# A change to a kernel

A Trainium2 kernel in raw Bass. Each change is traced through the code before it is run; then its result is given, and at the end why.

## The inputs

From the reference program:

~~~python
kernel_name = 'mk_lm_tower_d2_tok_ids768_r4_55d991'
~~~

The reference program's inputs, by name, type and shape:

~~~text
x: int32 [32, 128]
mask_BS_i1_0: int32 [32, 128]
L0_tok_tok_w: float32 [30522, 192]
L0_tok_pos_w: float32 [128, 192]
L0_tok_type_w: float32 [2, 192]
L0_tok_gamma: float32 [192]
L0_tok_beta: float32 [192]
L0_attn_Wq: float32 [192, 192]
L0_attn_Wk: float32 [192, 192]
L0_attn_Wv: float32 [192, 192]
L0_ffn_phi: float32 [64, 16, 192]
L0_ffn_ln_g: float32 [64, 192]
L0_ffn_ln_b: float32 [64, 192]
L0_ffn_w1: float32 [64, 192, 384]
L0_ffn_b1: float32 [64, 384]
L0_ffn_w2: float32 [64, 384, 192]
L0_ffn_b2: float32 [64, 192]
L1_attn_w_qkv: float32 [576, 192]
L1_attn_w_proj: float32 [192, 192]
L1_attn_b_proj: float32 [192]
L1_ffn_router_w: float32 [192, 8]
L1_ffn_w1: float32 [8, 192, 768]
L1_ffn_b1: float32 [8, 768]
L1_ffn_w2: float32 [8, 768, 192]
L1_ffn_b2: float32 [8, 192]
~~~

## The kernel

This version passes the check below. Parts that the changes do not touch are left out, as marked.

~~~python
from contextlib import ExitStack
import concourse.bass as bass
from concourse import mybir
import numpy as np
F32 = mybir.dt.float32
F32R = mybir.dt.float32r
I32 = mybir.dt.int32
ALU = mybir.AluOpType
ACT = mybir.ActivationFunctionType
AX_X = mybir.AxisListType.X
ds = bass.ds
P = 128
NB = 32
D = 192
DR = D - P
GB = 4
NG = NB // GB
NE0 = 64
SP_E = 16
NS = NE0 * SP_E
NC = NS // P
# ... lines 22 to 26 left out
CAP = P * NB // NE1
# ... lines 28 to 48 left out
        last = pe.transpose(main[:, j * P:(j + 1) * P], main_of(rows, j), ident[:])
    last.then_inc(turned, 1)
    for i in range(2):
        last = pe.transpose(rest[:, i * P:(i + 1) * P], rest_of(rows, i), ident[:])
# ... lines 53 to 63 left out
        last = pe.matmul(out, w, m, start=n == 0, stop=n == len(pairs) - 1, **kw)
# ... lines 65 to 101 left out
def tower_program(nc, ins, out):
    with ExitStack() as ctx:
        al = Alloc(nc, ctx)
        T = {}
        T["ident"] = al.sb("ident", [P, P])
        T["h_wide"] = al.sb("h_all_and_logits", [P, NB, D + NE1])
# ... lines 108 to 112 left out
        T["xs"] = nc.dram_tensor("slot_sums", [NS, NB, 1 + D], F32, kind="Internal").ap()
        T["lg"] = nc.dram_tensor("slot_logits", [NB, P, NC, P], F32, kind="Internal").ap()
        T["nm_rows"] = nc.dram_tensor("token_neg_max_rows", [NB, P], F32, kind="Internal").ap()
        T["nm"] = al.sb("token_neg_max", [P, NB])
        T["ys"] = nc.dram_tensor("slot_outputs", [NS, NB, D], F32, kind="Internal").ap()
# ... lines 118 to 122 left out
        with ExitStack() as c1:
            small = ExpertLoads(Alloc(nc, c1), al, "e0", NE0, H0, T["xs"].rearrange("s b d -> (s b) d"),
                                ins["w1_0"], ins["b1_0"], ins["w2_0"], (ins["ln_g"], ins["ln_b"]))
            with ExitStack() as c2:
# ... lines 127 to 131 left out
                for n, shape in (("M", [P, 2, D]), ("Wv", [P, 2, D]),
                                 ("causal", [P, P]), ("pos0", [P, D]), ("dtype", [P, D]),
                                 ("maskf", [P, NB]), ("gamma", [P, D]), ("beta", [P, D]),
                                 ("phiT0", [P, NS]), ("phiT1", [P, NS])):
                    T[n] = a2.sb(n, shape)
                T["ids"] = a2.sb("ids", [P, NB], I32)
                T["phi_norm"] = a2.sb("phi_norm", [P, 2, SP_E])
                tower_sems = tower_phase(nc, ins, T, small)
            with ExitStack() as c3:
                early = CombineLoads(Alloc(nc, c3), al, T, ins)
                expert_phase(nc, T, "e0", small, T["ys"].rearrange("s b d -> (s b) d"), ins["b2_0"], ACT.Gelu, al,
                             then=early)
                tower_sems.free_sems()
                with ExitStack() as c4:
                    large = ExpertLoads(Alloc(nc, c4), al, "e1", NE1, H1, T["xm"], ins["w1_1"], ins["b1_1"],
                                        ins["w2_1"], slots=early.slots)
                    large.xf, large.xhi, large.xlo, large.xst = small.xf, small.xhi, small.xlo, small.xst
                    combine_phase(nc, ins, T, out_rows, early, large, al)
# ... lines 150 to 233 left out
        past(pe, self.x_taken, 2 * u)
        turn_blocks(pe, banks[0], banks[1], self.rows[u], ident, self.turned)
    def first_take(self, act, banks):
        act.wait_ge(self.small_in, 16 * 7)
        for k, c in enumerate((4 * P, 2 * P)):
            act.wait_ge(self.turned, k + 1)
            act.activation(self.xf[:, k, 0:c], banks[k][:, 0:c], ACT.Identity, bias=self.lnb[:, k, 0:1],
                           scale=self.lng[:, k, 0:1]).then_inc(self.x_taken, 1)
    def first_round(self, act):
        act.wait_ge(self.x_taken, 2)
        act.activation(self.xhi[0][:, 0, :], self.xf[:, 0, :], ACT.Copy)
        round_rest(act, self.xst[0], self.xf[:, 1, 0:2 * P]).then_inc(self.x_hi_ready, 1)
    def first_w1_hi(self, dve):
        dve.wait_ge(self.w1_in[0], 48)
        dve.tensor_copy(self.w1hi[0][:], self.w1raw[0][:]).then_inc(self.w1_hi_ready, 1)
    def first_w1_lo(self, dve):
        dve.wait_ge(self.w1_hi_ready, 1)
        dve.tensor_tensor(self.w1lo[0][:], self.w1raw[0][:], self.w1hi[0][:].bitcast(F32), ALU.subtract
                          ).then_inc(self.w1_split, 1)
    def first_split(self, dve):
        dve.wait_ge(self.x_hi_ready, 1)
        dve.tensor_tensor(self.xlo[0][:], self.xf[:, 0, :], self.xhi[0][:, 0, :].bitcast(F32), ALU.subtract)
        less_rounded(dve, self.xst[0], self.xf[:, 1, 0:2 * P]).then_inc(self.x_split, 1)
    def second_take(self, dve, banks):
        dve.wait_ge(self.small_in, 16 * 7)
        wait_apart(dve, self.x_split, 1)
        for k, c in enumerate((4 * P, 2 * P)):
            dve.wait_ge(self.turned, 2 + k + 1)
            dve.tensor_scalar(self.xf[:, k, 0:c], banks[k][:, 0:c], self.lng[:, k, 1:2], self.lnb[:, k, 1:2],
                              ALU.mult, ALU.add).then_inc(self.x_taken, 1)
    def load_first_weights(self, sp):
        self.load_small(sp)
        for u in range(2):
            self.load_w1(sp, u, u)
            self.load_w2(sp, u, u)
class CombineLoads:
    def __init__(self, sb_of, sem_of, T, ins):
        sb, sem = sb_of.sb, sem_of.sem
        self.T, self.ins = T, ins
        self.lg = [sb(f"slot_logits{u}", [P, NC, P]) for u in range(2)]
        self.nmb = [sb(f"token_neg_max_rows{u}", [P, P]) for u in range(2)]
        self.Wraw, self.R = sb("Wqkv", [P, 2, 3 * D]), sb("router", [P, 2, NE1])
        self.Whi, self.Wlo = [sb(f"Wqkv_and_router_{n}", [P, 2, 3 * D + NE1], F32R) for n in ("hi", "lo")]
        self.WpT, self.R_in, self.WpT_in = sb("WprojT_two_parts", [P, 2, 2 * P]), sem("router_in"), sem("WprojT_in")
        self.cos, self.sin = sb("rope_cos", [P, 2 * D]), sb("rope_sin", [P, 2 * D])
        self.rank, self.numbers = sb("rank", [P, NE1]), sb("token_numbers", [P, NB])
        self.cT = sb("combineT", [P, NC, P])
        self.W_in, self.tables_in, self.router_in = sem("qkv_weights_in"), sem("attn1_tables_in"), sem("rank_in")
        self.lg_in = [sem(f"slot_logits_in{u}") for u in range(2)]
        self.W_hi_ready, self.W_split = sem("W_hi_ready"), sem("W_split")
        self.C_ready, self.C_exp = sem("C_ready"), sem("C_exp")
        self.Wp = sb("Wproj_and_router_two_parts", [P, 2, D + NE1])
        self.slots = [sb(f"slot_outputs_then_w1_part{k}", [P, NC * (D + 1)]) for k in range(2)]
        self.ysb = [w[:].rearrange("p (c d) -> p c d", c=NC) for w in self.slots]
        self.ys_in, self.ones_set = [sem(f"slot_out_in{u}") for u in range(2)], sem("ones_set")
        self.ys_last_in = [sem(f"last_slots_out_in{u}") for u in range(2)]
    def load_logits(self, sp, b):
        sp.dma_start(self.lg[b % 2][:], self.T["lg"][b]).then_inc(self.lg_in[b % 2], 16)
        sp.dma_start(self.nmb[b % 2][:], self.T["nm_rows"][b, :].partition_broadcast(P)).then_inc(self.lg_in[b % 2], 16)
    def load_outputs(self, sp, b, chunks, done):
        ys = self.T["ys"][:, b, :].rearrange("(c p) d -> p c d", p=P)
        sp.dma_start(self.ysb[b % 2][:, chunks, 0:D], ys[:, chunks, :]).then_inc(done[b % 2], 16)
    def first_outputs(self, sp, stored):
        for u in range(2):
# ... lines 298 to 308 stand in the diff
        for k, rows in ((0, slice(0, P)), (1, slice(0, DR)), (1, slice(DR, P))):
            sp.dma_start(self.Wraw[rows, k, :], ins["Wqkv"][0:P] if k == 0 else ins["Wqkv"][P:D]).then_inc(self.W_in, 16)
        for u in range(3):
            sp.wait_ge(self.T["kept_stored"][u], 16 * ((NG * NC // 2 + 2 - u) // 3))
        sp.wait_ge(self.T["nm_stored"], 16)
        for b in range(2):
            self.load_logits(sp, b)
        self.first_outputs(sp, stored)
        sp.dma_start(self.cos[:], ins["cos"]).then_inc(self.tables_in, 16)
        sp.dma_start(self.sin[:], ins["sin"]).then_inc(self.tables_in, 16)
        sp.dma_start(self.Wp[:, :, 0:D], ins["Wproj"]).then_inc(self.tables_in, 16)
        sp.dma_start(self.WpT[:, 0, :], ins["WprojT"][0:P]).then_inc(self.WpT_in, 16)
        sp.dma_start(self.WpT[0:DR, 1, :], ins["WprojT"][P:D]).then_inc(self.WpT_in, 16)
        for c, rows, of in ((0, slice(0, P), slice(0, P)), (1, slice(0, DR), slice(P, D)), (1, slice(DR, P), slice(P, D))):
            sp.dma_start(self.R[rows, c, :], ins["router"][of]).then_inc(self.R_in, 16)
        sp.dma_start(self.rank[:], ins["rank"].partition_broadcast(P)).then_inc(self.router_in, 16)
        sp.dma_start(self.numbers[:], ins["numbers"]).then_inc(self.router_in, 16)
    def scalar(self, act):
        act.wait_ge(self.W_in, 48)
        act.activation(self.Whi[:, :, 0:3 * D], self.Wraw[:], ACT.Copy).then_inc(self.W_hi_ready, 1)
        act.wait_ge(self.C_ready, 1)
        act.activation(self.cT[:], self.lg[0][:], ACT.Exp).then_inc(self.C_exp, 1)
    def gpsimd(self, pool):
        for u in range(2):
            pool.memset(self.ysb[u][:, :, D:], 1.0).then_inc(self.ones_set, 1)
    def vector(self, dve):
        dve.wait_ge(self.lg_in[0], 32)
        dve.tensor_tensor(self.lg[0][:], self.lg[0][:], self.nmb[0][:].unsqueeze(1).broadcast_to([P, NC, P]), ALU.add
                          ).then_inc(self.C_ready, 1)
        dve.wait_ge(self.W_hi_ready, 1)
        dve.tensor_tensor(self.Wlo[:, :, 0:3 * D], self.Wraw[:], self.Whi[:, :, 0:3 * D].bitcast(F32), ALU.subtract
                          ).then_inc(self.W_split, 1)
def tower_phase(nc, ins, T, small):
    with ExitStack() as ctx:
        al = Alloc(nc, ctx)
        sb, sem = al.sb, lambda n: al.sem(f"tower_{n}")
        bank, ident, h, half = T["bank"], T["ident"], T["h"], T["half"]
        ids = T["ids"]
        maski, type0, type1 = sb("maski", [P, NB], I32), sb("type0", [P, D]), sb("type1", [P, D])
        WqT0, WqT1 = sb("WqT0", [P, D + DR]), sb("WqT1", [DR, D + DR])
        Mhi, Mlo = sb("M_hi", [P, 2, P], F32R), sb("M_lo", [P, 2, P], F32R)
        M_rest = sb("M_rest_hi_and_lo", [P, 2, 2 * DR], F32R)
        Wvhi, Wvlo = sb("Wv_hi", [P, 2, D], F32R), sb("Wv_lo", [P, 2, D], F32R)
        M_hi_ready, M_split, Wv_hi_ready, Wv_split = sem("M_hi_ready"), sem("M_split"), sem("Wv_hi_ready"), sem("Wv_split")
        WkT0, WkT1 = sb("WkT0", [P, D]), sb("WkT1", [DR, D])
        half16 = sb("minus_half16", [P, SP_E])
        q_repeated = sem("q_columns_repeated")
        ids_in, tables_in, qk_in, wv_in, phi_in = (sem(n) for n in (
            "ids_in", "tables_in", "qk_in", "wv_in", "phi_in"))
        gathered = [sem(f"rows_gathered{g}") for g in range(NG)]
        consts, zeroed, qk_product, M_ready = sem("pool_constants"), sem("zeroed"), sem("qk_product"), sem("M_ready")
        phi_squares, phi_powed = sem("phi_squares"), sem("phi_powed")
        phi_scaled, phi_hi_ready, phi_ready = sem("phi_scaled"), sem("phi_hi_ready"), sem("phi_ready")
        vector_steps = sem("vector_steps")
        typed, xn = sb("typed", [P, GB, D]), small.rows_wide[0]
        st6, mv = sb("ln_stats", [P, GB, 6]), sb("ln_mean_var", [P, GB, 2])
        ve, rs = sb("ln_var_eps", [P, GB]), sb("ln_rstd", [P, GB])
        evar, erstd, xn_ready = sem("emb_var_ready"), sem("emb_rstd_ready"), sem("xn_ready")
        xT_done, xT_took = sem("xT_product"), sem("xT_took")
        xT = small.xf
        xThi, xTlo = small.xhi[0], small.xlo[0]
        xTboth, xT_hi_ready, xT_split = small.xst[0], sem("xT_hi_ready"), sem("xT_split")
        qT0, qT1 = sb("qT0", [P, GB * P]), sb("qT1_two_parts", [P, GB * P])
        v = sb("v", [P, GB, D])
# ... lines 373 to 387 left out
        stage = sb("slot_stage", [P, 3, GB, 1 + D])
# ... lines 389 to 391 left out
        stored = T["sums_stored"]
# ... lines 393 to 398 left out
        nm_rows = sb("token_max_rows", [NB, P])
# ... lines 400 to 407 left out
        def run_maxes(n):
            return n // NC * (NC - 1) + n % NC
        def kept_columns(n):
            return kept[:, n // 2 % 3, :, n % 2, :]
        def each_slot(slot):
            def group(g):
                return g if 0 <= g < NG else None
            def column(n):
                return n if 0 <= n < NG * NC else None
            for t in range(NG + 3):
                for s in range(NC):
                    n = (t - 3) * NC + s + 3
                    slot(t, s, group(t), group(t - 1), group(t - 2), column(n), column(n - 1), column(n - 2),
                         group(t - 4))
        with nc.Block() as block:
            @block.sync
            def _(sp):
# ... lines 425 to 442 left out
                def slot(t, s, e, a, x, n0, n1, n2, f):
                    if n0 is not None and n0 % 2:
                        g, c = divmod(n0 - 1, NC)
# ... lines 446 to 448 left out
                    if n2 is not None:
                        g, c = divmod(n2, NC)
                        sp.wait_ge(stage_ready, n2 + 1)
                        sp.dma_start(T["xs"][c * P:(c + 1) * P, g * GB:(g + 1) * GB, :],
                                     stage[:, n2 % 3, :, :]).then_inc(stored[n2 % 3], 16)
                    if t == LAST and s == 0:
                        for g in range(NG - 3, NG):
                            sp.wait_ge(stored[g * NC % 3], 16 * (g * NC // 3 + 1))
# ... lines 457 to 510 left out
            def _(dve):
# ... lines 512 to 595 left out
                def slot_input(x, s):
# ... lines 597 to 599 left out
                    if s == 1:
                        dve.wait_ge(xrstd, x + 1)
                        past(dve, sums_done, NC * (x - 2))
                        xx = x3[x % 3]
                        for j in range(GB):
                            places = ((slice(1, 1 + D), slice(0, D)),) if j % 2 == 0 else (
                                (slice(DR, D), slice(0, P)), (slice(0, DR), slice(P, D)))
# ... lines 607 to 617 left out
                def running_max(n):
                    d, c = divmod(n, NC)
# ... lines 620 to 635 left out
                def phi_normed(k):
                    dve.wait_ge(phi_powed, k + 1)
                    phi = T[f"phiT{k}"][:].rearrange("d (n p) -> d n p", p=SP_E)
                    dve.tensor_tensor(phi, phi, T["phi_norm"][:, k:k + 1, :].broadcast_to([P, NE0, SP_E]),
# ... lines 640 to 706 left out
                dve.memset(zero[:, :, 1:2], float(NB * P)).then_inc(zeroed, 1)
# ... lines 708 to 714 left out
            def _(act):
# ... lines 716 to 735 left out
                def evict(e_before, e, a, x, s):
# ... lines 737 to 748 left out
                    if s == 3 and x is not None:
                        past(act, logits, NC * (x - 1))
                        take(x3T_done, 2 * x + 1, T["x_hi"][x % 2][:], b5, x_hi_took)
                    if s == 4 and x is not None:
                        past(act, logits, NC * (x - 1))
# ... lines 754 to 762 left out
                def exps(n):
                    act.wait_ge(col_max, n + 1)
                    past(act, turned, n - 1)
                    for j in range(GB):
                        js = slice(j * P, (j + 1) * P)
# ... lines 768 to 780 left out
                def take_sums(n):
                    act.wait_ge(sums_done, n + 1)
                    past(act, stored[n % 3], 16 * (n // 3))
                    act.activation(stage[:, n % 3, :, :].rearrange("p (k j) d -> p k j d", k=2), U,
# ... lines 785 to 811 left out
                act.activation(nm_rows[:], b5[0:NB, 0:P], ACT.Copy).then_inc(nm_rows_ready, 1)
            @block.tensor
            def _(pe):
# ... lines 815 to 847 left out
                def scores(a):
                    pe.wait_ge(q_took, 2 * a + 2)
                    for j in range(GB):
                        c = slice(j * P, (j + 1) * P)
                        last = matmuls(pe, b7[:, c], [(qT0[:, c], xT[:, 0, c]), (qT1[:, c], xT[:, 1, c])])
                    last.then_inc(score_done, 1)
                def values(a, k):
# ... lines 855 to 858 left out
                    for j in range(2):
                        js = slice((2 * k + j) * P, (2 * k + j + 1) * P)
# ... lines 861 to 870 left out
                def attend(a, k):
                    pe.wait_ge(pT_took, a + 1)
                    for j in range(2):
                        js = slice((2 * k + j) * P, (2 * k + j + 1) * P)
# ... lines 875 to 887 left out
                def turn_max(f):
                    pe.wait_ge(run_max_ready, (f + 1) * (NC - 1))
                    pe.wait_ge(xT_took, 2 * min(f + 4, NG))
                    for j in range(GB):
                        js = slice(j * P, (j + 1) * P)
                        last = pe.transpose(b5[:, js], run_max[:, f % 2, js], ident[:])
                    last.then_inc(mT_done, 1)
                def logits_of(n):
                    d, c = divmod(n, NC)
# ... lines 897 to 902 left out
                    cs = slice(c * P, (c + 1) * P)
# ... lines 904 to 907 left out
                def turn_weights(n):
                    pe.wait_ge(exped, n + 1)
                    past(pe, disp_ready, n)
                    for j in range(GB):
                        js = slice(j * P, (j + 1) * P)
                        last = pe.transpose(b1[:, js], ls[:, n % 2, js], ident[:])
                    last.then_inc(turned, 1)
                def slot_sums(n):
                    pe.wait_ge(disp_ready, n + 1)
                    past(pe, stage_ready, n)
                    for j in range(GB):
                        last = pe.matmul(U[:, j // 2, j % 2, :], disp[:, n % 2, j * P:(j + 1) * P],
                                         x3[n // NC % 3][:, j, 0:1 + D], start=True, stop=True)
# ... lines 921 to 956 left out
                pe.transpose(b5[0:NB, 0:P], T["nm"][:], ident[:]).then_inc(nm_turned, 1)
                keep_busy(pe, T, bank[:, 6, :], 6)
        return al
def past(eng, sem, value, wait=None):
# ... lines 961 to 965 left out
def expert_phase(nc, T, name, L, dst, b2, act_fn, sem_of, routed_to=None, then=None):
# ... lines 967 to 970 left out
    with ExitStack() as ctx:
# ... lines 972 to 987 left out
        stage = [sb(f"stage{u}", [P, 4, D]) for u in range(2)]
        ysum = [sb(f"ysum{u}", [P, 4, D]) for u in range(2)] if routed else stage
# ... lines 990 to 993 left out
            turned, x_taken, x_hi_ready, x_split = L.turned, L.x_taken, L.x_hi_ready, L.x_split
        hf, loaded = sb("h_full", [P, MT, 512]), sb("table_loaded", [P, 1])
        rows_in, w1_in, w2_in, small_in = L.rows_in, L.w1_in, L.w2_in, L.small_in
        b2_in, stored = [sem(f"b2_in{u}") for u in range(2)], [sem(f"stored{u}") for u in range(2)]
        w1_hi_ready, w1_split = L.w1_hi_ready, L.w1_split
        act_steps = sem("act_steps")
        w1_done, w2_done = sem("w1_product"), sem("w2_product")
        acted, y_added = sem("acted"), sem("y_added")
        if routed:
            tags = [sb(f"tags{u}", [P, 4, TAG]) for u in range(2)]
            numbers = [sb(f"token_numbers{u}", [P, 4, 1], I32) for u in range(2)]
            tags_in, gated = [sem(f"tags_in{u}") for u in range(2)], sem("gated")
        def f32(ap):
            return ap.bitcast(F32)
        def hbank(u, m):
            return bank[:, 2 + (u * MT + m) % 2, :]
        def in_quarters(n):
            return routed and isinstance(n, int) and n == n_exp - 1
        def quarter(j):
            return bank[:, 4 + j, 0:D]
        def ybank(u):
            return bank[:, 4 + 2 * u:6 + 2 * u, 0:2 * D]
        def each_pair(eng, turn):
            turn(0)
            with eng.Fori(1, turns - 2) as i:
                turn(i)
            turn(turns - 2)
            turn(turns - 1)
        with nc.Block() as block:
            @block.sync
            def _(sp):
                def load_rows(n, u):
                    if ln is not None:
                        past(sp, normed, n - 1)
                        L.load_sums(sp, n, u)
                        return
                    past(sp, turned, 2 * (n - 1))
                    L.load_rows(sp, n, u)
                def load_w1(n, u):
                    past(sp, w1_split, n - 1)
                    L.load_w1(sp, n, u)
                def load_w2(n, u):
                    past(sp, w2_done, halves * (n - 1))
                    L.load_w2(sp, n, u)
                def turn(i):
                    for u in range(2):
                        n = i * 2 + u
                        if ln is not None and (not isinstance(n, int) or n + 4 < n_exp):
                            load_rows(n + 4, u)
                        if not isinstance(n, int) or n + 3 < n_exp:
                            load_w1(n + 3, 1 - u)
                        if ln is None and (not isinstance(n, int) or n + 4 < n_exp):
                            load_rows(n + 4, u)
                        if not isinstance(n, int) or n + 2 < n_exp:
                            load_w2(n + 2, u)
                if routed:
                    load_rows(2, 0)
                load_w1(2, 0)
                if routed:
                    load_rows(3, 1)
                if not routed:
                    for k in range(3):
                        sp.wait_ge(T["sums_stored"][k], 16 * ((NG * NC + 2 - k) // 3))
                    sp.wait_ge(T["xm_filled"], 16 * NE1 * CAP // (4 * P))
# ... lines 1058 to 1063 stand in the diff
            if ln is not None:
                @block.gpsimd
                def _(pool):
                    def turn(i):
                        for u in range(2):
                            n = i * 2 + u
                            pool.wait_ge(var_ready, n + 1)
                            past(pool, normed, n - 1)
                            pool.tensor_tensor(rs[u][:], ve[u][:], half[:], ALU.pow).then_inc(rstd_ready, 1)
                    with pool.Fori(1, turns - 1) as i:
                        turn(i)
                    turn(turns - 1)
                    then.gpsimd(pool)
            if routed:
                @block.gpsimd
                def _(pool):
                    def turn(i):
                        for u in range(2):
                            n = i * 2 + u
                            for j in range(4):
                                if in_quarters(n):
                                    wait_apart(pool, gated, 2 * n + j + 1)
                                elif j % 2 == 0:
                                    wait_apart(pool, gated, 2 * n + j // 2 + 1)
                                pool.indirect_dma_start(
                                    out=routed_to,
                                    out_offset=bass.IndirectOffsetOnAxis(ap=numbers[u][:, j, :], axis=0),
                                    in_=ysum[u][:, j, :], in_offset=None, bounds_check=NB * P - 1,
                                    oob_is_err=False, compute_op=ALU.add).then_inc(stored[u], 16)
                    each_pair(pool, turn)
            @block.tensor
            def _(pe):
                def turn_rows(n, u):
                    if ln is not None:
                        pe.wait_ge(normed, n + 1)
                    else:
                        pe.wait_ge(rows_in[u], 48 * (n // 2 + 1) if isinstance(n, int) else (n - u) * 24 + 48)
                    if routed:
                        past(pe, x_split, n)
                    else:
                        past(pe, x_taken, 2 * n)
                    turn_blocks(pe, bank[:, 0, :], bank[:, 1, :], rows[u], ident, turned)
                def turn(i):
                    for u in range(2):
                        n = i * 2 + u
                        begun = 2 if routed and isinstance(n, int) and n == 0 else 0
                        pe.wait_ge(w1_split, n + 1)
                        if begun:
                            pe.wait_ge(x_hi_ready, 1)
                            for m in range(begun):
                                ms = slice(m * P, (m + 1) * P)
                                pe.matmul(hbank(u, m), w1hi[u][:, 0, ms], xhi[u][:, 0, :], start=True, stop=False)
                                pe.matmul(hbank(u, m), w1lo[u][:, 0, ms], xhi[u][:, 0, :], start=False, stop=False)
                        pe.wait_ge(x_split, n + 1)
                        for m in range(begun):
                            ms = slice(m * P, (m + 1) * P)
                            pe.matmul(hbank(u, m), w1hi[u][:, 0, ms], xlo[u][:], start=False, stop=False)
                            pe.matmul(hbank(u, m), w1hi[u][:, 1, ms], xst[u][:], start=False, stop=False)
                            pe.matmul(hbank(u, m), w1lo[u][:, 1, ms], xst[u][:], start=False, stop=True
                                      ).then_inc(w1_done, 1)
                        if begun:
                            turn_rows(1, 1)
                        for m in range(begun, MT):
                            past(pe, acted, n * MT + m - 1)
                            ms = slice(m * P, (m + 1) * P)
# ... lines 1129 to 1136 left out
                        past(pe, y_added, halves * (n if in_quarters(n) else n - 1))
                        for j in range(4):
                            js = slice(j * P, (j + 1) * P)
# ... lines 1140 to 1157 left out
            def _(act):
# ... lines 1159 to 1190 left out
                def send(n, u):
                    if routed:
                        past(act, gated, 2 * (n - 1))
                        parts = 4 if in_quarters(n) else 2
                        for k in range(parts):
                            js = slice(k * 4 // parts, (k + 1) * 4 // parts)
                            act.wait_ge(y_added, 2 * n + k + 1)
                            act.activation(stage[u][:, js, :], ysum[u][:, js, :], act_fn).then_inc(act_steps, 1)
                    else:
                        act.wait_ge(y_added, n + 1)
                        act.dma_start(dst[ds(n * 512, 512), :].rearrange("(p j) d -> p j d", j=4),
                                      stage[u][:]).then_inc(stored[u], 16)
# ... lines 1203 to 1235 left out
                if then is not None:
                    then.scalar(act)
                send(n_exp - 1, 1)
            @block.vector
            def _(dve):
# ... lines 1241 to 1273 left out
                def turn(i):
                    for u in range(2):
# ... lines 1276 to 1288 left out
                        if then is not None and isinstance(n, int) and n == n_exp - 1:
                            then.vector(dve)
                        dve.wait_ge(b2_in[u], 16 * (i + 1))
                        past(dve, stored[u], (64 if routed else 16) * i)
                        y_out = ysum[u][:].rearrange("p (a c) d -> p a c d", a=2)
                        y_in = ybank(u).rearrange("p a (c d) -> p a c d", c=2)
                        if in_quarters(n):
                            dve.wait_ge(tags_in[u], 16 * (i + 1))
                            dve.tensor_copy(numbers[u][:], tags[u][:, :, 1:2])
                            for j in range(4):
                                dve.wait_ge(w2_done, 2 * n + j + 1)
                                dve.tensor_tensor(ysum[u][:, j, :], quarter(j), b2s[u][:], ALU.add
                                                  ).then_inc(y_added, 1)
                                dve.wait_ge(act_steps, 2 * n + j + 1)
                                dve.tensor_scalar(ysum[u][:, j, :], stage[u][:, j, :], tags[u][:, j, 0:1], None, ALU.mult
                                                  ).then_inc(gated, 1)
                            continue
                        for k in range(halves):
                            part = slice(k * (2 // halves), (k + 1) * (2 // halves))
                            dve.wait_ge(w2_done, halves * n + k + 1)
                            dve.tensor_tensor(y_out[:, part], y_in[:, part], b2s[u][:].unsqueeze(1).unsqueeze(1)
                                              .broadcast_to([P, 2 // halves, 2, D]), ALU.add).then_inc(y_added, 1)
                def gate(n, u, i):
                    dve.wait_ge(tags_in[u], 16 * (i + 1))
                    dve.tensor_copy(numbers[u][:], tags[u][:, :, 1:2])
                    for k in range(2):
                        js = slice(2 * k, 2 * k + 2)
                        dve.wait_ge(act_steps, 2 * n + k + 1)
                        dve.tensor_tensor(ysum[u][:, js, :], stage[u][:, js, :],
# ... lines 1318 to 1321 left out
def combine_phase(nc, ins, T, out, early, large, sem_of):
    with ExitStack() as ctx:
# ... lines 1324 to 1326 left out
        lg, nmb, cT, Whi, Wlo = early.lg, early.nmb, early.cT, early.Whi, early.Wlo
        cos, sin, rank, numbers = early.cos, early.sin, early.rank, early.numbers
        ysb = early.ysb
        cinv = sb("row_inv", [P, 1])
        st6, mv = sb("ln45_stats", [P, 2, 6]), sb("ln45_mean_var", [P, 2, 2])
        ve, rs4, rs5 = sb("ln45_var_eps", [P, 2]), sb("ln4_rstd", [P, 1]), sb("ln5_rstd", [P, 4])
        std4, plus_half = sb("ln4_std", [P, 4]), sb("plus_half", [P, 1])
        Rc, minus_mean = sb("router_centred", [P, 2, NE1]), -1.0 / D
        x4 = sb("x4", [P, D + DR])
        x4hi, x4lo, x4both = sb("x4T_hi", [P, 2 * P], F32R), sb("x4T_lo", [P, P], F32R), sb("x4T_hi_over_lo", [P, P], F32R)
        Wp = early.Wp
        straight, crossed = sb("rope_straight", [P, 2 * D]), sb("rope_crossed", [P, 2 * D])
        qk = sb("qk_padded", [P, 2 * NH, 2 * HD])
        vs = [sb(f"v_by_head{u}", [P, NH, 2 * HD]) for u in range(2)]
        kqT = sb("headsT_kq", [P, 2, 3 * P])
        nmx = sb("head_neg_max", [P, 4, 3])
        pr = sb("probs", [P, 4, 3, P])
        pT = sb("probsT1", [P, 4, 3, P])
        esum, einv = sb("head_exp_sum", [P, 4, 3]), sb("head_inv", [P, 4, 3])
        einv_wide, oT = sb("head_inv_wide", [P, 2, P]), sb("oT", [P, 2 * P])
        einvT = sb("head_invT", [P, 2 * P])
        x5 = [sb(f"x5_rows{k}", [P, 2, TAG + D]) for k in range(3)]
        upto, ones = sb("upto", [P, P]), sb("ones", [P, P])
        limit, so_far_wide = sb("expert_limit", [P, NE1]), sb("counted_so_far", [P, P])
        nlm, lx = sb("router_neg_max", [P, 2]), sb("router_less_max", [P, 2, NE1])
        lex, lsum = sb("router_exp", [P, 2, NE1]), sb("router_sum", [P, 2])
        ranked, first = sb("ranked", [P, 2, NE1]), sb("first", [P, 2])
        onehot_wide, over = sb("onehot", [P, P]), sb("over_limit", [P, 2, NE1])
        onehot, so_far = [w[:, 0:2 * NE1].rearrange("p (j e) -> p j e", e=NE1) for w in (onehot_wide, so_far_wide)]
        rows8, row_f = sb("row_by_expert", [P, 2, NE1]), sb("row_of_token", [P, 2])
        to_i = [sb(f"to_i{k}", [P, 2], I32) for k in range(3)]
        tables_in, router_in, lg_in = early.tables_in, early.router_in, early.lg_in
        ys_in = early.ys_in
        out_stored, steps = sem("out_stored"), sem("combine_vector_steps")
        scattered = [sem(f"scattered{k}") for k in range(3)]
        S = {n: sem(n) for n in (
            "values_padded", "padded", "pool_tables", "Y_done",
            "h2_ready", "ln4_var", "ln4_rstd", "ln5_var", "ln5_rstd", "x4_ready", "x4T_done", "x4_hi_ready", "x4_split",
            "qk_done", "v_done", "v_took", "rope_ready", "qkT_done", "qk_took",
            "S_done", "head_max", "S_exp", "pT_done", "pT_took", "o_ready", "einv_ready", "head_out_done", "einvT_done", "einvT_took",
            "p_done", "h3_ready", "logits_read", "ln4_std", "ones_table", "half_set", "R_summed", "R_centred", "R_hi_ready",
            "R_split", "WpR_done", "WpR_took", "lex_summed",
            "router_exped", "chosen", "counted", "counts_read", "placed", "numbered")}
        S.update(ones_set=early.ones_set, W_split=early.W_split, C_ready=early.C_ready, C_exp=early.C_exp)
        head_out, head_inv = bank[:, 1, 0:2 * P], bank[:, 3, 2 * P:4 * P]
        x4T = bank[:, 0, 2 * P:4 * P]
        projected = bank[:, 1, 0:D + NE1]
        R_sums, WpR = bank[:, 5, 0:NE1], bank[:, 6, 0:2 * NE1].rearrange("p (g e) -> p g e", e=NE1)
        counts_out = bank[:, 7, 0:2 * NE1].rearrange("p (j e) -> p j e", e=NE1)
        NPAIR = NB // 2
        def combine_weights(b):
            return lg[1][:] if b == 1 else cT[:]
        def each_turn(turn):
            def batch(b):
                return b if 0 <= b < NB else None
            def pair(first_turn, t):
                k, odd = divmod(t - first_turn, 2)
                return k if odd == 0 and 0 <= k < NPAIR else None
            for t in range(NB + 5):
                turn(t, t % 2, batch(t + 1), batch(t), batch(t - 1), batch(t - 2), batch(t - 3),
                     pair(4, t), pair(5, t), pair(6, t))
        with nc.Block() as block:
            @block.sync
            def _(sp):
                def load_logits(b):
                    past(sp, S["C_exp"], b - 1)
                    if b == 3:
                        sp.wait_ge(S["Y_done"], 2)
                    early.load_logits(sp, b)
# ... lines 1396 to 1402 stand in the diff
                    if t + 2 < NB:
                        load_logits(t + 2)
                    if t == NB - 4:
                        large.load_first_weights(sp)
                    if 0 <= t - 4 < NB:
                        sp.wait_ge(S["h3_ready"], t - 3)
                        sp.dma_start(out[(t - 4) * P:(t - 3) * P, :], h[:, t - 4, :]).then_inc(out_stored, 16)
                each_turn(turn)
                for k in range(3):
                    sp.wait_ge(scattered[k], 32 * ((NPAIR + 2 - k) // 3))
                large.load_rows(sp, 0, 0)
                sp.wait_ge(out_stored, 16 * NB)
            @block.gpsimd
            def _(pool):
                pool.memset(ones[:], 1.0).then_inc(S["ones_table"], 1)
                pool.memset(plus_half[:], 0.5).then_inc(S["half_set"], 1)
                pool.memset(qk[:], 0.0).then_inc(S["padded"], 1)
                for u in range(2):
                    pool.memset(vs[u][:], 0.0).then_inc(S["values_padded"], 1)
                def scatter(w, j):
                    pool.indirect_dma_start(
                        out=T["xm"], out_offset=bass.IndirectOffsetOnAxis(ap=to_i[w % 3][:, j:j + 1], axis=0),
                        in_=x5[w % 3][:, j, :], in_offset=None, bounds_check=NE1 * CAP - 1,
                        oob_is_err=False).then_inc(scattered[w % 3], 16)
                def powers4(y):
                    pool.wait_ge(S["ln4_var"], y + 1)
                    pool.tensor_tensor(rs4[:], ve[:, 0:1], half[:, 0:1], ALU.pow).then_inc(S["ln4_rstd"], 1)
                    if y == 0:
                        pool.wait_ge(S["half_set"], 1)
                    past(pool, S["v_took"], y - 3)
                    pool.tensor_tensor(std4[:, y % 4:y % 4 + 1], ve[:, 0:1], plus_half[:], ALU.pow
                                       ).then_inc(S["ln4_std"], 1)
                def rsqrt5(p):
                    pool.wait_ge(S["ln5_var"], p + 1)
                    past(pool, S["router_exped"], p // 2 - 1)
                    pool.tensor_tensor(rs5[:, p % 4:p % 4 + 1], ve[:, 1:2], half[:, 0:1], ALU.pow
                                       ).then_inc(S["ln5_rstd"], 1)
                def turn(t, u, n, y, q, a, p, r, z, w):
                    if w is not None:
                        pool.wait_ge(S["placed"], w + 1)
                        pool.wait_ge(S["numbered"], w + 1)
                        scatter(w, 0)
                    if y is not None:
                        powers4(y)
                    if p is not None:
                        rsqrt5(p)
                    if w is not None:
                        scatter(w, 1)
                    if t == 1:
                        pool.memset(upto[:], 1.0).then_inc(S["pool_tables"], 1)
                        pool.wait_ge(S["pool_tables"], 1)
                        pool.affine_select(out=upto[:], in_=upto[:], compare_op=ALU.is_ge, fill=0.0, base=0,
                                           pattern=[[1, P]], channel_multiplier=-1).then_inc(S["pool_tables"], 1)
                    if z is not None:
                        if z == 0:
                            pool.wait_ge(router_in, 32)
                        past(pool, scattered[z % 3], 32 * (z // 3))
                        pool.tensor_copy(x5[z % 3][:, :, 1:2], numbers[:, 2 * z:2 * z + 2].unsqueeze(2)
                                         ).then_inc(S["numbered"], 1)
                each_turn(turn)
            @block.tensor
            def _(pe):
                def sum_router():
                    pe.wait_ge(early.R_in, 48)
                    pe.wait_ge(S["ones_table"], 1)
                    matmuls(pe, R_sums, [(ones[:], early.R[:, 0, :]), (ones[0:DR], early.R[0:DR, 1, :])]
                            ).then_inc(S["R_summed"], 1)
                def project_router():
                    pe.wait_ge(early.WpT_in, 32)
                    pe.wait_ge(S["R_centred"], 1)
                    for g in range(2):
                        gs = slice(g * P, (g + 1) * P)
                        last = matmuls(pe, WpR[:, g, :], [(early.WpT[:, 0, gs], Rc[:, 0, :]),
                                                          (early.WpT[0:DR, 1, gs], Rc[0:DR, 1, :])])
                    last.then_inc(S["WpR_done"], 1)
                def outputs_of(y, u):
                    pe.wait_ge(ys_in[u], 16 * (y // 2 + 1))
                    pe.wait_ge(S["C_exp"], y + 1)
                    past(pe, S["h2_ready"], y)
                    if y > 1:
                        pe.wait_ge(S["x4_split"], y)
# ... lines 1484 to 1490 stand in the diff
                def heads_of(o, c, done):
                    matmuls(pe, o, [
                        (x4hi[:, 0:P], Whi[:, 0, c]), (x4hi[:, 0:P], Wlo[:, 0, c]), (x4lo[:], Whi[:, 0, c]),
                        (x4both[:], Whi[:, 1, c]), (x4both[:], Wlo[:, 1, c])]).then_inc(S[done], 1)
                def turn(t, u, n, y, q, a, p, r, z, w):
                    if t > NB:
                        keep_busy(pe, T, bank[:, 0, :], 2 if t == NB + 2 else 6)
                    if y is not None:
                        if y == 0:
                            keep_busy(pe, T, bank[:, 6, :], 2)
                            pe.wait_ge(S["ones_set"], 2)
                            outputs_of(0, 0)
                            sum_router()
                            outputs_of(1, 1)
                        elif y > 1:
                            outputs_of(y, u)
                    if q is not None:
                        if q == 0:
                            project_router()
                            pe.wait_ge(S["W_split"], 1)
                        pe.wait_ge(S["x4_split"], q + 1)
                        past(pe, S["qk_took"], q)
                        heads_of(bank[:, 2, 0:2 * D], slice(0, 2 * D), "qk_done")
                    if p is not None:
                        if p == 0:
                            pe.wait_ge(tables_in, 48)
                            pe.wait_ge(S["WpR_took"], 1)
                        pe.wait_ge(S["o_ready"], p + 1)
                        matmuls(pe, projected, [(oT[:, g * P:(g + 1) * P], Wp[:, g, :]) for g in range(2)]
                                ).then_inc(S["p_done"], 1)
                    if a is not None:
                        for k in range(3):
                            pe.wait_ge(S["S_exp"], 4 * a + 2 + k)
                            for m in range(4):
                                s, g = divmod(k * 4 + m, 3)
                                last = pe.transpose(bank[:, 4 + k, m * P:(m + 1) * P], pr[:, s, g, :], ident[:])
                            last.then_inc(S["pT_done"], 1)
                    if z is not None:
                        pe.wait_ge(S["S_exp"], 4 * (NB if a is None else a + 1))
                        past(pe, S["counts_read"], z)
                        if z == 0:
                            pe.wait_ge(S["pool_tables"], 2)
                        pe.wait_ge(S["chosen"], z + 1)
                        matmuls(pe, bank[:, 7, 0:P], [(upto[:], onehot_wide[:]), (ones[:], so_far_wide[:])]
                                ).then_inc(S["counted"], 1)
                    if q is not None:
                        if q == 0:
                            keep_busy(pe, T, bank[:, 4, :], 6)
                        pe.wait_ge(S["rope_ready"], q + 1)
                        for k in (0, 1):
                            if k == 1:
                                past(pe, S["h3_ready"], q - 1)
                            for g in range(3):
                                last = pe.transpose(
                                    bank[:, 2 - k, g * P:(g + 1) * P],
                                    qk[:, k * NH + 4 * g:k * NH + 4 * g + 4, :].rearrange("p a d -> p (a d)"),
                                    ident[:])
                        last.then_inc(S["qkT_done"], 1)
                    if q is not None:
                        past(pe, S["v_took"], q)
                        if q == 0:
                            pe.wait_ge(S["R_split"], 1)
                            pe.wait_ge(S["WpR_took"], 1)
                        heads_of(bank[:, 3, 0:D + NE1], slice(2 * D, 3 * D + NE1), "v_done")
# ... lines 1555 to 1559 left out
                    if a is not None:
                        past(pe, S["v_took"], min(a + 1, NB))
# ... lines 1562 to 1566 left out
                    if q is not None:
# ... lines 1568 to 1572 left out
                        for g in range(3):
                            gs = slice(g * P, (g + 1) * P)
                            for s in range(4):
                                rows = slice(32 * s, 32 * s + HD)
# ... lines 1577 to 1580 left out
                    if a is not None:
                        past(pe, S["qk_took"], min(t, NB))
# ... lines 1583 to 1585 left out
                        if t > NB:
# ... lines 1587 to 1597 left out
            def _(act):
# ... lines 1599 to 1626 left out
                def turn(t, u, n, y, q, a, p, r, z, w):
# ... lines 1628 to 1636 left out
                    if z is not None and t != NB + 1:
# ... lines 1638 to 1658 left out
                    if a is not None:
                        past(act, S["v_done"], min(a + 2, NB))
# ... lines 1661 to 1663 left out
                    if z is not None and t == NB + 1:
                        exp_logits(z)
                    if t == NB + 1:
# ... lines 1667 to 1673 left out
            def _(dve):
                st = Steps(dve, steps)
                def less_max(b, chunks=slice(0, NC)):
# ... lines 1677 to 1680 left out
                    if chunks.stop == NC:
# ... lines 1682 to 1689 left out
                def centre_router():
                    dve.wait_ge(S["R_summed"], 1)
                    dve.wait_ge(early.R_in, 48)
                    dve.scalar_tensor_tensor(Rc[:], R_sums.unsqueeze(1).broadcast_to([P, 2, NE1]), minus_mean, early.R[:],
# ... lines 1694 to 1718 left out
                def turn(t, u, n, y, q, a, p, r, z, w):
# ... lines 1720 to 1757 left out
                    if n is not None and t >= 2:
                        less_max(n, slice(0, NC // 2))
# ... lines 1760 to 1839 left out
                    if n is not None and t >= 1:
                        less_max(n, slice(0 if t == 1 else NC // 2, NC))
# ... lines 1842 to 1858 left out
                    if t == NB + 4:
# ... lines 1860 to 1866 left out
def host_layout(inputs):
    a = {k: np.asarray(v) for k, v in inputs.items()}
    return {
# ... lines 1870 to 1877 left out
        "numbers": np.ascontiguousarray(np.arange(NB * P, dtype=np.float32).reshape(NB, P).T),
# ... lines 1879 to 1902 left out
def kernel(**inputs):
# ... lines 1904 to 1907 left out
    ins = {n: nc.dram_tensor(f"in_{n}", v.shape, mybir.dt.from_np(v.dtype), kind="ExternalInput").ap()
           for n, v in arrays.items()}
    out = nc.dram_tensor("out", (NB, P, D), F32, kind="ExternalOutput").ap()
# ... lines 1911 to 1913 left out
~~~

## The check

Each version is built for the chip and then run in the instruction-level simulator with its race detector on. The run must end, and the outputs must be finite and agree with the reference within bounds. A version can fail by a data race, a semaphore race, a deadlock, NaN or inf, wrong values, a read of memory that it has not written, or a refusal by the build. The simulator fills memory that was never written with NaN and refuses most reads of bytes that still belong to an earlier tile.

## Change 1, to the kernel above

~~~diff
--- before.py
+++ after.py
@@ -298,11 +298,16 @@
             sp.wait_ge(stored[u], 16 * (NE0 - NE0 // NC) // 2)
         for b in range(2):
             self.load_outputs(sp, b, slice(0, NC - 1), self.ys_in)
-    def last_outputs(self, sp):
+    def last_outputs(self, sp, stored, y_added, stage):
+        own = P - P // (NE0 // NC)
+        last = (NC - 1) * P
         for u in range(2):
-            sp.wait_ge(self.stored[u], 16 * NE0 // 2)
+            sp.wait_ge(stored[u], 16 * (NE0 // 2 - u))
         for b in range(2):
-            self.load_outputs(sp, b, slice(NC - 1, NC), self.ys_last_in)
+            sp.dma_start(self.ysb[b][0:own, NC - 1, 0:D], self.T["ys"][last:last + own, b, :]).then_inc(self.ys_last_in[b], 16)
+        sp.wait_ge(y_added, NE0)
+        for b in range(2):
+            sp.dma_start(self.ysb[b][own:P, NC - 1, 0:D], stage[0:P:NB // 4, b, :]).then_inc(self.ys_last_in[b], 16)
     def sync(self, sp, stored):
         ins = self.ins
         self.stored = stored
@@ -1058,6 +1063,7 @@
                 each_pair(sp, turn)
                 if then is not None:
                     then.sync(sp, stored)
+                    then.last_outputs(sp, stored, y_added, stage[1])
                 if routed:
                     for u in range(2):
                         sp.wait_ge(stored[u], 64 * turns)
@@ -1396,7 +1402,6 @@
                 def load_outputs(b):
                     past(sp, S["Y_done"], b - 1)
                     early.load_outputs(sp, b, slice(0, NC), ys_in)
-                early.last_outputs(sp)
                 def turn(t, u, n, y, q, a, p, r, z, w):
                     if 2 <= t + 1 < NB:
                         load_outputs(t + 1)
@@ -1484,7 +1489,7 @@
                     for c in range(NC):
                         if y < 2 and c == NC - 1:
                             keep_busy(pe, T, bank[:, 6, :], 6 if y == 0 else 0)
-                            pe.wait_ge(early.ys_last_in[u], 16)
+                            pe.wait_ge(early.ys_last_in[u], 32)
                         last = pe.matmul(bank[:, 0, 0:D + 1], combine_weights(y)[:, c, :], ysb[u][:, c, :],
                                          start=c == 0, stop=c == NC - 1)
                     last.then_inc(S["Y_done"], 1)
~~~

### Trace

1. The diff in order.
 - `last_outputs` takes `stored`, `y_added` and `stage`. The wait on `stored[u]` drops from 512 for both parities to `16 * (NE0 // 2 - u)`. The single load of chunk 7 becomes a DRAM load of partitions 0 to own and an SBUF copy of partitions own to 128 from `stage`. All four DMAs increment `ys_last_in[b]`.
 - The sync stream of `expert_phase` calls `then.last_outputs(sp, stored, y_added, stage[1])` after `then.sync`.
 - The sync stream of `combine_phase` loses `early.last_outputs(sp)`.
 - PE in `outputs_of` waits `early.ys_last_in[u]` for 32 instead of 16.

2. Shapes and rows. NE0 = 64 and NC = 8, so `NE0 // NC` = 8, `P // 8` = 16, own = 112 and last = 896. The DRAM load reads `ys[896:1008, b, :]`, shape [112, 192], into `ysb[b][0:112, 7, 0:D]`, also [112, 192]. Each expert owns SP_E = 16 slots, so slots 896 to 1007 belong to experts 56 to 62, and 1008 to 1023 to expert 63.

3. Does `stage[0:P:NB // 4, b, :]` hold expert 63's rows for batch b? The store is `dst[ds(n * 512, 512), :].rearrange("(p j) d -> p j d", j=4)`, and dst is `s b d -> (s b) d`. Row 4p + j within the expert has slot p // 8 and batch 4(p % 8) + j. Batch 0 needs p = 0, 8, ..., 120 with j = 0, and batch 1 needs the same p with j = 1. The slice steps by 8 and takes j = b, giving 16 rows for slots 1008 to 1023 in order, destined for partitions 112 to 127. The values are right. Expert 63 is odd, so its buffer is `stage[1]`, as passed.

4. Is the strided operand legal? The step of 8 partitions is in dim 0 of a DMA access pattern. The Trainium skill's DMA page warns about non-leading dims that step partitions and takes the partition from dim 0. Later dims here stay in the row, so this closes. Both sides are F32 in SBUF.

5. Is `stage[1]` written before the copy? Unrouted, `ysum` is `stage`. DVE writes it with `.then_inc(y_added, 1)` once per expert, since ACT waits `y_added, n + 1`. After expert 63 the count is 64, and SP waits `sp.wait_ge(y_added, NE0)` = 64. Only that last addition reaches 64. ACT's store only reads the same bytes, so two readers do not conflict.

6. Can the wait of 496 on `stored[1]` be met by the wrong DMA? Odd experts 1 to 61 are 31 stores, 31 * 16 = 496. Expert 63's store could fill a missing count only if it flew together with expert 61's. DVE runs `past(dve, stored[u], ... 16 * i)` with i = 31, i.e. 496, before it writes expert 63's `ysum[1]`, and the store waits for `y_added` 64. The two stores are therefore apart. For u = 0 the wait is 512, covering all 32 even experts, 62 included. Chunk 7's DRAM rows are landed before the partial loads.

7. Deadlock? SP issues every load of `then.sync` before it waits for `y_added` 64. DVE's `then.vector` for expert 63 needs `lg_in[0]` 32 and `W_hi_ready`. ACT's `then.scalar` needs `W_in` 48 and `C_ready`. All these come from loads already issued, so no cycle forms.

8. Counts at PE. `ys_last_in[b]` receives 16 from the DRAM piece and 16 from the SBUF piece. The wait of 32 is the full sum, so no partial count passes. The ones in columns D onwards come from the Pool memset under `ones_set` and are not touched. Chunks 0 to 6 load under `ys_in`, disjoint from chunk 7.

9. What did the removed wait of 512 on `stored[1]` also cover? The combine's remaining batches load whole columns: `early.load_outputs(sp, b, slice(0, NC), ys_in)` reads `self.T["ys"][:, b, :]`, slots 0 to 1023, so expert 63's slots too. Before the change SP had waited `stored[1]` >= 512 at the start of the combine, ahead of every such load on the same queue. After it, SP has waited 496 only.

10. Does another line order expert 63's store before those loads? At t = 1, `load_outputs(2)` does `past(sp, S["Y_done"], 1)`. `Y_done` 1 follows from `ys_in[0]`, `C_exp` and `ys_last_in[0]` 32. That last count now comes from the bypass, which reads `stage[1]` and never depends on the ACT store. The store is ACT's last act in the block: `send(n_exp - 1, 1)` is directly followed by `@block.vector`. The block's sync stream waits for all of its stores at its end only under `if routed:`. So no printed wait reaches 512.

11. Might the queues or the block boundary order them? The store is issued on ACT and the load on SP. The Trainium skill's DMA page states that DMAs are ordered for a kernel only by the completion semaphore, not by queue or engine. The routed block ends with an explicit wait on `stored`, for Pool's indirect DMAs. The Trainium skill does not say what a block end does. Lines 1203 to 1235 and the start of the combine's ACT stream are left out; the former precede the last send, so they cannot wait for it.

12. The overlap by hand: store 63 writes `ys[1008:1024, 0:32, :]`, and the load for b = 2 reads `ys[1008:1024, 2, :]` into `ysb[0]`. Batch 3 does the same into `ysb[1]`. Write and read of the same DRAM bytes have no happens-before edge. In time the store probably lands first, so values may well be right, but the ordering is missing on every schedule.

13. Weighing. Slots, strides, counts and the SBUF copy all close. What remains is the dropped completion of expert 63's store: `stored[1]` at 512 is awaited nowhere in the printed lines before `load_outputs(2)`. A race detector should report that DRAM pair before any output is compared; wrong values would be a rarer, later sign. The forecast is a data race on `ys`.

Verdict before the run: it fails with a data race (chance of passing: 17 in 100).

### Result

The version failed with a data race.

~~~text
RaceCondition: Single-core race (core 0)
READ(slot_outputs) without proper synchronization with prior op WRITE(slot_outputs) that updates e0_stored1 to 512, but this READ only waited on e0_stored1 >= 496. Both are SDMA packets (numbered per (queue, engine) ring, over the whole run, in the order their producers registered them): prior is packets on HWDGE queue of Activation (qActDynamicHW) engines 0,1,2,3,4,5,6,7,8,9,10,11,12,13,14,15 (#133 on engine 0); current is packets on HWDGE queue of SP (qSPDynamicHW) engines 0,1,2,3,4,5,6,7,8,9,10,11,12,13,14,15 (#468 on engine 0): different DMA queues, and nothing but a waited semaphore order [cut]
Prior Instruction I-5812 : ACT DMACopy wait:S[e0_y_added]>=64 out=[dt.float32@slot_outputs_set+6193152:[[768, 128], [1, 768]]] in=[dt.float32@e0_stage1_set:[[768, 128], [1, 768]]] queue=qActDynamicHW mode=Copy oob_is_err=True cce_op=AluOpType.bypass single_packet=False ant_dge_precooked=True  update:S[e0_stored1]+=16
Current Instruction I-6102 :  SP DMACopy wait:S[Y_done]>=1 out=[dt.float32@slot_outputs_then_w1_part0_set:[[1544, 128], [193, 8], [1, 192]]] in=[dt.float32@slot_outputs_set+384:[[6144, 128], [786432, 8], [1, 192]]] queue=qSPDynamicHW mode=Copy oob_is_err=True cce_op=AluOpType.bypass single_packet=False ant_dge_precooked=True  update:S[slot_out_in0]+=16
~~~

## Trying a fix

Steps 9 to 12 found this fault. I-5812 is expert 63's ACT store, which brings `e0_stored1` to 512; I-6102 is SP's load of batch 2. SP had waited 496 only. A repair must supply the 512 wait at the start of the combine's SP stream, which also covers batches 3 to 31.

~~~diff
--- before.py
+++ after.py
@@ -1403,4 +1403,5 @@
                     past(sp, S["Y_done"], b - 1)
                     early.load_outputs(sp, b, slice(0, NC), ys_in)
+                sp.wait_ge(early.stored[1], 16 * NE0 // 2)
                 def turn(t, u, n, y, q, a, p, r, z, w):
                     if 2 <= t + 1 < NB:
~~~

The wait of 512 precedes every whole-column load on SP, and the SBUF bypass for batches 0 and 1 stays in front of it. The store needs only `y_added` 64, so no cycle forms. The remaining risk is `stage[1]`: combine tiles may reuse its bytes, and engines other than SP no longer wait for the store's read before their first writes. Left-out allocation lines decide that, so some doubt stays. Chance of passing: 77 in 100.

The patched version passed the check.

The run confirms that SP's wait for 512 orders the store before the later loads; the patched version was not run on a chip. It cures the fault and keeps the bypass, but also holds `load_logits(2)` at t = 0. "must supply the 512 wait at the start" is too strict: just before batch 2's load suffices. "no longer wait" is false of Pool: `pool.memset(ones[:], 1.0)` had no wait before the change either.

## Why change 1 failed

The deciding rule is on the Trainium skill's DMA page: a DMA that reads what an earlier DMA wrote must be ordered after a wait for the earlier one's full completion count, and the queue or engine does not give that order. Before the change, `early.last_outputs(sp)` gave that order for the whole combine, since its waits for the full count stood on SP ahead of `each_turn(turn)`.

On a chip the load could read stale DRAM rows, since nothing else holds it back. The store has likely landed by then, but no chip run shows that.

The trace in hindsight. The forecast was right. Steps 9 and 10 decided it, and step 12's pair for b = 2 is the pair in the message. Recounted: own 112, slots 896 to 1007 and 1008 to 1023, 31 * 16 = 496, 32 * 16 = 512, `ys_last_in` 32. Step 11 left open what a block end does and what the hidden start of the combine's ACT stream does; the message settles that neither orders the pair for the checker. The pass of the patched version, which keeps the bypass and both 32 counts, supports steps 3 to 8 in the simulator.

To carry over. When a load is rerouted around a DRAM store and its completion wait is lowered or removed, list every later access that conflicts with that store, on any engine or queue, and check that each is still ordered after the store's completion, directly or through other waits, for instance by a wait for the store's full count.
